# A change to a kernel

A Trainium2 kernel in Tile. Each change is traced through the code before it is run; then its result is given, and at the end why.

## The reference

~~~python
import numpy as np
import jax
import jax.numpy as jnp
def _softmax(x, axis=-1):
    return jax.nn.softmax(x, axis=axis)
def _gelu(x):
    return jax.nn.gelu(x, approximate=True)
def _silu(x):
    return jax.nn.silu(x)
def _sigmoid(x):
    return jax.nn.sigmoid(x)
def _layernorm(x, axis=-1, eps=1e-05):
    m = jnp.mean(x, axis=axis, keepdims=True)
    v = jnp.var(x, axis=axis, keepdims=True)
    return (x - m) / jnp.sqrt(v + eps)
def _scatter_add(tgt, idx, src, axis=0):
    return tgt.at[idx].add(src)
def _segment_sum(src, seg, n):
    return jax.ops.segment_sum(src, seg, n)
kernel_name = 'mk_prb_d1_jaxref_r2_013e1a'
def setup_inputs(seed: int=0):
    np.random.seed(seed)
    _w = jnp.asarray
    def _L0_attn_setup():
        import jax, jax.numpy as jnp
        import numpy as np
        H = 2048
        D = H // 4
        key = jax.random.key(seed)
        k1, k2, k3, k4, k5 = jax.random.split(key, 5)
        x = jax.random.normal(k1, (4, 2048, H), dtype=jnp.float32)
        s_in = 1.0 / np.sqrt(H)
        Wqkv = jax.random.normal(k2, (H, 3 * D), dtype=jnp.float32) * s_in
        bqkv = jax.random.normal(k3, (3 * D,), dtype=jnp.float32) * 0.01
        Wo = jax.random.normal(k4, (D, H), dtype=jnp.float32) * (1.0 / np.sqrt(D))
        bo = jax.random.normal(k5, (H,), dtype=jnp.float32) * 0.01
        return {'x': x, 'Wqkv': Wqkv, 'bqkv': bqkv, 'Wo': Wo, 'bo': bo}
    _L0_attn_in = _L0_attn_setup()
    def _L0_ffn_setup():
        import jax, jax.numpy as jnp
        import numpy as np
        IN_F = 2048
        OUT_F = 2048
        RANK = 8
        NUM_EXPERTS = 64
        TOP_K = 16
        ROUTER_DIM = 16
        ALPHA = 32
        SCALING = ALPHA / TOP_K
        BOTTLENECK = NUM_EXPERTS * RANK
        key = jax.random.key(seed)
        ks = jax.random.split(key, 5)
        x = jax.random.normal(ks[0], (4, 2048, IN_F), dtype=jnp.float32)
        bound_a = float(np.sqrt(6.0 / IN_F))
        A_w = jax.random.uniform(ks[1], (BOTTLENECK, IN_F), jnp.float32, -bound_a, bound_a)
        B_w = jax.random.normal(ks[2], (OUT_F, BOTTLENECK), dtype=jnp.float32) * 0.02
        Wq_w = jax.random.normal(ks[3], (ROUTER_DIM, IN_F), dtype=jnp.float32) * 0.02
        keys = jax.random.normal(ks[4], (NUM_EXPERTS, ROUTER_DIM), dtype=jnp.float32) * 0.01
        return {'x': x, 'A_w': A_w, 'B_w': B_w, 'Wq_w': Wq_w, 'keys': keys}
    _L0_ffn_in = _L0_ffn_setup()
    _d = {'L0_attn_x': _L0_attn_in['x'], 'L0_attn_Wqkv': _L0_attn_in['Wqkv'], 'L0_attn_bqkv': _L0_attn_in['bqkv'], 'L0_attn_Wo': _L0_attn_in['Wo'], 'L0_attn_bo': _L0_attn_in['bo'], 'L0_ffn_A_w': _L0_ffn_in['A_w'], 'L0_ffn_B_w': _L0_ffn_in['B_w'], 'L0_ffn_Wq_w': _L0_ffn_in['Wq_w'], 'L0_ffn_keys': _L0_ffn_in['keys']}
    _x0 = _d['L0_attn_x']
    _d['L0_attn_x'] = jax.random.normal(jax.random.fold_in(jax.random.key(seed), 1), (2, 2048, 2048), dtype=_x0.dtype)
    del _x0
    return _d
def reference(L0_attn_x, L0_attn_Wqkv, L0_attn_bqkv, L0_attn_Wo, L0_attn_bo, L0_ffn_A_w, L0_ffn_B_w, L0_ffn_Wq_w, L0_ffn_keys):
    def _L0_attn_ref(x, Wqkv, bqkv, Wo, bo):
        import jax, jax.numpy as jnp
        import numpy as np
        H = 2048
        D = H // 4
        B, S, C = x.shape
        d = C // 4
        qkv = jnp.einsum('bsc,cf->bsf', x, Wqkv) + bqkv
        qkv = qkv.reshape(B, S, 3, d)
        q, k, v = (qkv[:, :, 0], qkv[:, :, 1], qkv[:, :, 2])
        scale = 1.0 / jnp.sqrt(jnp.float32(d)).astype(x.dtype)
        attn = jnp.einsum('bqd,bkd->bqk', q, k) * scale
        attn = jax.nn.softmax(attn, axis=-1)
        out = jnp.einsum('bqk,bkd->bqd', attn, v)
        return jnp.einsum('bqd,dc->bqc', out, Wo) + bo
    def _L0_ffn_ref(x, A_w, B_w, Wq_w, keys):
        import jax, jax.numpy as jnp
        import numpy as np
        IN_F = 2048
        OUT_F = 2048
        RANK = 8
        NUM_EXPERTS = 64
        TOP_K = 16
        ROUTER_DIM = 16
        ALPHA = 32
        SCALING = ALPHA / TOP_K
        BOTTLENECK = NUM_EXPERTS * RANK
        q = jnp.einsum('bsd,rd->bsr', x, Wq_w)
        scores = jnp.einsum('bsr,er->bse', q, keys)
        top_vals, top_idx = jax.lax.top_k(scores, TOP_K)
        top_w = jax.nn.softmax(top_vals, axis=-1)
        gate = jnp.sum(jax.nn.one_hot(top_idx, NUM_EXPERTS, dtype=top_w.dtype) * top_w[..., None], axis=-2)
        z = jnp.einsum('bsd,nd->bsn', x, A_w)
        z = z.reshape(*z.shape[:-1], NUM_EXPERTS, RANK)
        z_gated = (z * gate[..., None]).reshape(*z.shape[:-2], BOTTLENECK)
        out = jnp.einsum('bsn,on->bso', z_gated, B_w) * SCALING
        return out
    x = L0_attn_x
    xn = _layernorm(x, axis=-1)
    x = x + _L0_attn_ref(xn, L0_attn_Wqkv, L0_attn_bqkv, L0_attn_Wo, L0_attn_bo) + _L0_ffn_ref(xn, L0_ffn_A_w, L0_ffn_B_w, L0_ffn_Wq_w, L0_ffn_keys)
    return x
_drawn_inputs = setup_inputs
def setup_inputs(seed=0):
    import zlib
    import numpy as np
    out = dict(_drawn_inputs(seed))
    spreads = {}
    factors = {'L0_attn_bqkv': 5.802, 'L0_attn_bo': 5.737}
    for name, (base, spread) in spreads.items():
        noise = np.random.default_rng([zlib.crc32(name.encode()), seed]).standard_normal(out[name].shape)
        drawn = base * np.exp(spread * noise) if base else spread * noise
        out[name] = jnp.asarray(drawn.astype(out[name].dtype))
    for name, factor in factors.items():
        out[name] = (out[name] * factor).astype(out[name].dtype)
    return out
~~~

## The kernel

This version passes the check below. Lines that stand in the diff are not repeated here, as marked.

~~~python
from contextlib import ExitStack
import concourse.bass as bass
import concourse.tile as tile
from concourse import mybir
from concourse.masks import make_identity
from concourse._compat import with_exitstack
F32 = mybir.dt.float32
FR = mybir.dt.float32r
AF = mybir.ActivationFunctionType
ALU = mybir.AluOpType
AX = mybir.AxisListType
PSUM = bass.MemoryType.PSUM
DRAM = bass.MemoryType.DRAM
P = 128
C = 2048
NCH = C // P
D = 512
ND = D // P
NE = 64
RANK = 8
RD = 16
TOPK = 16
T = 512
NT = T // P
VH = (D + RD) // 2
EPS = 1e-5
SCALE = 1.0 / (512.0 ** 0.5)
LOW = -3.0e38
# ... lines 29 to 60 stand in the diff
    k_d = [scratch(f"k_d{i}_", ND) for i in range(NB)]
# ... lines 62 to 383 stand in the diff
    from concourse.bass_utils import run_bass_kernel_spmd
    x = np.ascontiguousarray(inputs["L0_attn_x"]).reshape(-1, C)
    ntok = x.shape[0]
    wqkv = np.asarray(inputs["L0_attn_Wqkv"])
    bqkv = np.asarray(inputs["L0_attn_bqkv"])
    a_t = np.asarray(inputs["L0_ffn_A_w"]).T
    b_t = np.asarray(inputs["L0_ffn_B_w"]).T
    wq_t = np.asarray(inputs["L0_ffn_Wq_w"]).T
    stat = np.concatenate([wqkv[:, : 2 * D], a_t], axis=1)
    stat = stat.reshape(NCH, P, 3 * ND, P).transpose(2, 1, 0, 3)
    vr = np.concatenate([wqkv[:, 2 * D :], wq_t], axis=1)
    vr = vr.reshape(NCH, P, 2, VH).transpose(2, 1, 0, 3)
    ob = np.concatenate([np.asarray(inputs["L0_attn_Wo"]), b_t], axis=0)
    ob = ob.reshape(2 * ND, P, C // T, T).transpose(2, 1, 0, 3)
    data = {
        "x": x,
        "xT": x.T,
        "wst": stat,
        "wvr": vr,
        "wob": ob,
        "bqk": bqkv[: 2 * D].reshape(2 * ND, P).T,
        "bv": bqkv[2 * D :].reshape(1, D),
        "bo": np.asarray(inputs["L0_attn_bo"]).reshape(1, C),
        "keysT": np.asarray(inputs["L0_ffn_keys"]).T,
    }
    data = {f"in_{k}": np.ascontiguousarray(v) for k, v in data.items()}
    nc = bacc.Bacc("TRN2", target_bir_lowering=False, num_devices=1)
    args = [nc.dram_tensor(k, v.shape, mybir.dt.from_np(v.dtype), kind="ExternalInput").ap() for k, v in data.items()]
    args.append(nc.dram_tensor("out_y", (ntok, C), F32, kind="ExternalOutput").ap())
    with tile.TileContext(nc) as tc:
        attn_ffn_kernel(tc, *args)
    r = run_bass_kernel_spmd(nc, [data], core_ids=[0])
    return np.asarray(r.results[0]["out_y"]).reshape(np.asarray(inputs["L0_attn_x"]).shape)
~~~

## The check

Each version is built for the chip and then run in the instruction-level simulator with its race detector on. The run must end, and the outputs must be finite and agree with the reference within bounds. A version can fail by a data race, a semaphore race, a deadlock, NaN or inf, wrong values, a read of memory that it has not written, or a refusal by the build. The simulator fills memory that was never written with NaN and refuses most reads of bytes that still belong to an earlier tile. Tile gives a tile its slot at its first write; tiles of one tag take their slots in the order in which the code first writes them, while other ready work may be reordered; a deadlock over slots is found when the kernel is built. The race detector takes semaphore waits and drains, with what follows from them, as order. Queue order serves between TensorE's matmuls and transposes, except in the row-tile case below; on another engine it does not order a compute instruction's write after an earlier compute instruction's read, whatever the distance. It also counts as data races, when nothing orders them, two engines on one PSUM bank and 32-partition quadrant, reads included; two matmuls from different row tiles of one tiling mode into one bank and quadrant; and two Pool instructions in which different Q7 cores both read or both write the same 16 partitions, the cores being counted from each operand's start partition. A wait on an engine's compute instruction covers its earlier compute instructions. Most reads of SBUF or PSUM bytes last written under another tensor's name are refused, padding included.

## Change 1, to the kernel above

~~~diff
--- before.py
+++ after.py
@@ -29,32 +29,47 @@
 LAG = 19
 def raw(ap):
     return ap.bitcast(F32)
+class Ring:
+    def __init__(self, pool, *tags):
+        self.pool, self.tags, self.n = pool, tags, 0
+    def __call__(self, shape, dtype, name):
+        t = self.tags[self.n % len(self.tags)]
+        self.n += 1
+        return self.pool.tile(shape, dtype, name=name, tag=t, bufs=1)
+PASSES = ((1, 0), (0, 1), (0, 0))
 @with_exitstack
 def attn_ffn_kernel(ctx: ExitStack, tc, x, xT, wst, wvr, wob, bqk, bv, bo, keysT, out):
     nc = tc.nc
     NTOK = x.shape[0]
     SEQ = 2048
     NB = NTOK // T
-    NBATCH = NTOK // SEQ
     BPB = SEQ // T
     NK = SEQ // P
+    KC = 2 * ND
+    NN = C // T
     dram = ctx.enter_context(tc.tile_pool(name="scratch", bufs=1, space=DRAM))
     const = ctx.enter_context(tc.tile_pool(name="const", bufs=1))
+    sb = ctx.enter_context(tc.tile_pool(name="sb", bufs=1))
     psum = ctx.enter_context(tc.tile_pool(name="psum", bufs=1, space=PSUM))
+    def big(*js):
+        return Ring(sb, *(f"B{j}" for j in js))
+    def half(*js):
+        return Ring(sb, *(f"H{j}" for j in js))
     def acc():
         return psum.tile([P, T], F32, name="acc", tag="acc", bufs=7)
     def misc(shape=None):
         return psum.tile(shape or [P, T], F32, name="misc", tag="misc", bufs=1)
     ident = const.tile([P, P], F32, name="ident")
     make_identity(nc, ident)
-    ones = const.tile([P, P], F32, name="ones")
-    nc.vector.memset(ones, 1.0)
-    bqk_sb = const.tile([P, 2 * ND], F32, name="bqk_sb")
-    nc.sync.dma_start(bqk_sb, bqk)
+    nhalf = const.tile([P, NT], F32, name="nhalf")
+    nc.gpsimd.memset(nhalf, -0.5)
     def split_hi(hi, src):
         nc.scalar.copy(hi, src)
     def split_lo(lo, src, hi):
         nc.vector.tensor_tensor(lo, src, raw(hi), ALU.subtract)
+    def product(ps, st, mv, first, last):
+        for n, (a_, b_) in enumerate(PASSES):
+            nc.tensor.matmul(ps, st(a_), mv(b_), start=first and n == 0, stop=last and n == 2)
     def scratch(name, n):
         return [dram.tile([P, 2, T], F32, name=f"{name}{j}") for j in range(n)]
     q_d = [scratch(f"q_d{i}_", ND) for i in range(NB)]
@@ -62,322 +77,504 @@
     v_d = [scratch(f"v_d{i}_", NT) for i in range(NB)]
     z_d = [scratch(f"z_d{i}_", ND) for i in range(NB)]
     o_d = [scratch(f"o_d{i}_", ND) for i in range(NB)]
-    with ExitStack() as a:
-        pool = lambda name: a.enter_context(tc.tile_pool(name=name, bufs=1, reuse_waits="tile"))
-        pa = pool("proj")
-        bv_bc = pa.tile([P, D], F32, name="bv_bc")
+    pending = []
+    def store(dst, src):
+        pending.append((dst, src))
+    def flush():
+        for dst, src in pending:
+            nc.sync.dma_start(dst, src)
+        pending.clear()
+    r_xh = big(*range(22))
+    r_xs = big(22, 23, 24)
+    r_mb = big(25, 26)
+    r_ev = big(27, 28, 29, 30, 31)
+    r_wh = big(32, 33, 34, 35, 36, 37, 38, 39)
+    r_xc = half(0, 1, 2, 3)
+    r_g = half(4, 5, 6, 7)
+    r_ws = half(8, 9, 10, 11)
+    r_zt = half(12)
+    r_gT = half(13)
+    r_vt = half(14, 15)
+    r_sc = half(16)
+    r_wk = half(17)
+    r_qT = half(18)
+    bv_bc = half(19)([P, D], F32, "bv_bc")
+    kblk = half(20)([P, NT, NE], F32, "kblk")
+    bqk_sb = const.tile([P, 2 * ND], F32, name="bqk_sb")
+    def constants():
+        nc.sync.dma_start(bqk_sb, bqk)
         nc.sync.dma_start(bv_bc, bv.to_broadcast([P, D]))
-        kblk = pa.tile([P, NT, NE], F32, name="kblk")
         nc.gpsimd.memset(kblk, 0.0)
         for t in range(NT):
             nc.sync.dma_start(kblk[32 * t : 32 * t + RD, t, :], keysT)
-        nhalf = pa.tile([P, NT], F32, name="nhalf")
-        nc.gpsimd.memset(nhalf, -0.5)
-        def stats(i):
-            mv = pa.tile([P, NT, 2], F32, name="mv", bufs=2)
+    def rstd(dst, var, n):
+        ve = const.tile([P, NT], F32, name="ve", bufs=2)
+        nc.vector.tensor_scalar(ve[:, :n], var, EPS, None, ALU.add)
+        nc.gpsimd.tensor_tensor(dst, ve[:, :n], nhalf[:, :n], ALU.pow)
+    def row_stats(mv, xs, parts, st):
+        for xt in xs:
+            for h in range(xt.shape[1] // 512):
+                nc.vector.bn_stats(st[:, parts, :], xt[:, h * 512 : (h + 1) * 512])
+                parts += 1
+        if parts == 4:
+            nc.vector.bn_aggr(mv, st)
+        return parts
+    def stats(i):
+        mv = const.tile([P, NT, 2], F32, name="mv", bufs=2)
+        for t in range(NT):
+            st = const.tile([P, 4, 6], F32, name="st6", bufs=2)
+            parts = 0
+            for c in range(2):
+                xs = r_xs([P, 1024], F32, "xs")
+                r0 = i * T + t * P
+                nc.sync.dma_start(xs, x[r0 : r0 + P, c * 1024 : (c + 1) * 1024])
+                parts = row_stats(mv[:, t, :], [xs], parts, st)
+        mr = const.tile([P, 2, NT], F32, name="mr", bufs=2)
+        nc.vector.tensor_copy(mr[:, 0, :], mv[:, :, 0])
+        rstd(mr[:, 1, :], mv[:, :, 1], NT)
+        pt = misc([2 * NT, P])
+        nc.tensor.transpose(pt, mr.rearrange("p a t -> p (a t)"), ident)
+        ts = const.tile([2 * NT, P], F32, name="ts", bufs=1)
+        nc.scalar.copy(ts, pt)
+        sd = dram.tile([2 * NT, P], F32, name=f"sd{i}")
+        nc.sync.dma_start(sd, ts)
+        mb = r_mb([P, 2, T], F32, "mb")
+        nc.sync.dma_start(
+            mb.rearrange("p a t -> p (a t)"),
+            sd.rearrange("a b -> (a b)").unsqueeze(0).to_broadcast([P, 2 * T]),
+        )
+        return mb
+    def norm(i, mb):
+        xn = []
+        for c in range(NCH):
+            xc = r_xc([P, T], F32, "xc")
+            nc.sync.dma_start(xc, xT[c * P : (c + 1) * P, i * T : (i + 1) * T])
+            nc.vector.tensor_tensor(xc, xc, mb[:, 0, :], ALU.subtract)
+            nc.vector.tensor_tensor(xc, xc, mb[:, 1, :], ALU.mult)
+            xh = r_xh([P, 2, T], FR, "xh")
+            split_hi(xh[:, 0, :], xc)
+            split_lo(xh[:, 1, :], xc, xh[:, 0, :])
+            xn.append(xh)
+        return xn
+    def weights(src, shape):
+        ws = r_ws([P, *shape], F32, "ws")
+        nc.sync.dma_start(ws, src)
+        wh = r_wh([P, 2, *shape], FR, "wh")
+        split_hi(wh[:, 0], ws)
+        split_lo(wh[:, 1], ws, wh[:, 0])
+        return wh
+    def values_out(i, t, h, vs, qr, ps):
+        w = VH if h == 0 else D - VH
+        sl = slice(h * VH, h * VH + w)
+        vt = r_vt([P, VH], F32, "vt")
+        nc.vector.tensor_tensor(vt[:, :w], ps[:, :w], bv_bc[:, sl], ALU.add)
+        split_hi(vs[:, 0, sl], vt[:, :w])
+        split_lo(vs[:, 1, sl], vt[:, :w], vs[:, 0, sl])
+        if h == 1:
+            nc.scalar.copy(qr[:, t, :RD], ps[:, w:VH])
+            store(v_d[i][t], raw(vs))
+    def router_in():
+        qr = const.tile([P, NT, 32], F32, name="qr", bufs=2)
+        nc.gpsimd.memset(qr, 0.0)
+        return qr
+    def values(i, xn):
+        vs = [r_ev([P, 2, D], FR, "vs") for t in range(NT)]
+        qr = router_in()
+        for h in range(2):
+            ps = [acc() for t in range(NT)]
+            for c2 in range(NCH // 2):
+                wh = weights(wvr[h, :, 2 * c2 : 2 * c2 + 2, :], [2, VH])
+                for cc in range(2):
+                    c = 2 * c2 + cc
+                    for t in range(NT):
+                        sl = slice(t * P, (t + 1) * P)
+                        product(
+                            ps[t][:, :VH], lambda a: xn[c][:, a, sl], lambda b: wh[:, b, cc, :],
+                            c == 0, c == NCH - 1,
+                        )
+            flush()
             for t in range(NT):
-                st = pa.tile([P, 4, 6], F32, name="st", bufs=2)
-                for c in range(2):
-                    xs = pa.tile([P, 1024], F32, name="xs", bufs=3)
-                    r0 = i * T + t * P
-                    nc.sync.dma_start(xs, x[r0 : r0 + P, c * 1024 : (c + 1) * 1024])
-                    for h in range(2):
-                        nc.vector.bn_stats(st[:, 2 * c + h, :], xs[:, h * 512 : (h + 1) * 512])
-                nc.vector.bn_aggr(mv[:, t, :], st)
-            mr = pa.tile([P, 2, NT], F32, name="mr", bufs=2)
-            nc.vector.tensor_copy(mr[:, 0, :], mv[:, :, 0])
-            ve = pa.tile([P, NT], F32, name="ve", bufs=2)
-            nc.vector.tensor_scalar(ve, mv[:, :, 1], EPS, None, ALU.add)
-            nc.gpsimd.tensor_tensor(mr[:, 1, :], ve, nhalf, ALU.pow)
-            pt = misc([2 * NT, P])
-            nc.tensor.transpose(pt, mr.rearrange("p a t -> p (a t)"), ident)
-            ts = pa.tile([2 * NT, P], F32, name="ts", bufs=2)
-            nc.scalar.copy(ts, pt)
-            sd = dram.tile([2 * NT, P], F32, name=f"sd{i}")
-            nc.sync.dma_start(sd, ts)
-            mb = pa.tile([P, 2, T], F32, name="mb", bufs=2)
-            nc.sync.dma_start(
-                mb.rearrange("p a t -> p (a t)"),
-                sd.rearrange("a b -> (a b)").unsqueeze(0).to_broadcast([P, 2 * T]),
+                values_out(i, t, h, vs[t], qr, ps[t])
+        return qr
+    def first_block():
+        xs0 = [r_xs, r_xs, r_xs] + [big(j) for j in range(16, 21)]
+        xn = [r_xh([P, 2, T], FR, "xh") for c in range(NCH)]
+        rows, mv = {}, const.tile([P, NT, 2], F32, name="mv", bufs=2)
+        rs = const.tile([P, NT], F32, name="rs")
+        def load(t, cols):
+            rows[t] = [xs0[2 * t + c]([P, 1024], F32, "xs") for c in range(2)]
+            for c in range(2):
+                for h in range(1024 // cols):
+                    a = h * cols
+                    nc.sync.dma_start(
+                        rows[t][c][:, a : a + cols],
+                        x[t * P : (t + 1) * P, c * 1024 + a : c * 1024 + a + cols],
+                    )
+        def normal(t):
+            st = const.tile([P, 4, 6], F32, name="st6", bufs=2)
+            row_stats(mv[:, t, :], rows[t], 0, st)
+            rstd(rs[:, t : t + 1], mv[:, t, 1:2], 1)
+            for c in range(2):
+                for h in range(2):
+                    v = rows[t][c][:, h * 512 : (h + 1) * 512]
+                    nc.vector.tensor_scalar(
+                        v, v, mv[:, t, 0:1], rs[:, t : t + 1], ALU.subtract, ALU.mult
+                    )
+        def turn(t):
+            sl = slice(t * P, (t + 1) * P)
+            for g in range(NCH // 4):
+                pt = acc()
+                for j in range(4):
+                    c = 4 * g + j
+                    k = (c % 8) * P
+                    nc.tensor.transpose(pt[:, j * P : (j + 1) * P], rows[t][c // 8][:, k : k + P], ident)
+                for j in range(4):
+                    c = 4 * g + j
+                    pj = pt[:, j * P : (j + 1) * P]
+                    split_hi(xn[c][:, 0, sl], pj)
+                    split_lo(xn[c][:, 1, sl], pj, xn[c][:, 0, sl])
+        def pieces(c2):
+            return [weights(wvr[h, :, 2 * c2 : 2 * c2 + 2, :], [2, VH]) for h in range(2)]
+        def mul(ps, wh, t, c2):
+            sl = slice(t * P, (t + 1) * P)
+            for cc in range(2):
+                c = 2 * c2 + cc
+                for h in range(2):
+                    product(
+                        ps[t % 2][h][:, :VH], lambda a: xn[c][:, a, sl], lambda b: wh[h][:, b, cc, :],
+                        c == 0, c == NCH - 1,
+                    )
+        N2 = NCH // 2
+        EARLY = 2
+        vs = [r_ev([P, 2, D], FR, "vs") for t in range(NT)]
+        qr = router_in()
+        load(0, 512)
+        normal(0)
+        wh = {}
+        wh[0] = pieces(0)
+        load(1, 1024)
+        turn(0)
+        wh[1] = pieces(1)
+        constants()
+        ps = [[acc() for h in range(2)] for t in range(2)]
+        for c2 in range(EARLY):
+            mul(ps, wh[c2], 0, c2)
+        normal(1)
+        turn(1)
+        for c2 in range(EARLY):
+            mul(ps, wh[c2], 1, c2)
+        load(2, 1024)
+        load(3, 1024)
+        for c2 in range(EARLY, N2):
+            w = pieces(c2)
+            mul(ps, w, 0, c2)
+            mul(ps, w, 1, c2)
+            if c2 in (3, 5):
+                normal(c2 // 2 + 1)
+            if c2 in (5, 7):
+                turn(c2 // 2)
+        for t in range(2):
+            for h in range(2):
+                values_out(0, t, h, vs[t], qr, ps[t][h])
+        ps = [[acc() for h in range(2)] for t in range(2)]
+        for c2 in range(N2):
+            w = pieces(c2)
+            mul(ps, w, 2, c2)
+            mul(ps, w, 3, c2)
+        flush()
+        for t in range(2, 4):
+            for h in range(2):
+                values_out(0, t, h, vs[t], qr, ps[t % 2][h])
+        return xn, qr
+    def router(i, qr):
+        pt = misc([P, P])
+        nc.tensor.transpose(pt, qr.rearrange("p t r -> p (t r)"), ident)
+        qT = r_qT([P, P], F32, "qT")
+        nc.scalar.copy(qT, pt)
+        psc = misc([P, NT, NE])
+        nc.tensor.matmul(
+            psc.rearrange("p t e -> p (t e)"), qT, kblk.rearrange("p t e -> p (t e)"),
+            start=True, stop=True,
+        )
+        sc = r_sc([P, NT, NE], F32, "sc")
+        nc.scalar.copy(sc, psc)
+        wk = r_wk([P, NT, NE], F32, "wk")
+        m8 = const.tile([P, NT, 2, 8], F32, name="m8")
+        for t in range(NT):
+            nc.vector.max(m8[:, t, 0, :], sc[:, t, :])
+            nc.vector.match_replace(wk[:, t, :], m8[:, t, 0, :], sc[:, t, :], LOW)
+            nc.vector.max(m8[:, t, 1, :], wk[:, t, :])
+            nc.vector.match_replace(wk[:, t, :], m8[:, t, 1, :], wk[:, t, :], LOW)
+        nc.vector.tensor_tensor(
+            sc, sc, m8[:, :, 0, 0:1].to_broadcast([P, NT, NE]), ALU.subtract
+        )
+        nc.scalar.activation(sc, sc, AF.Exp)
+        nc.vector.scalar_tensor_tensor(wk, wk, LOW, sc, ALU.is_equal, ALU.mult)
+        sm = const.tile([P, NT], F32, name="sm")
+        nc.vector.tensor_reduce(sm, wk, AX.X, ALU.add)
+        nc.vector.reciprocal(sm, sm)
+        nc.vector.tensor_scalar(sm, sm, 2.0, None, ALU.mult)
+        nc.vector.tensor_tensor(
+            wk, wk, sm.unsqueeze(2).to_broadcast([P, NT, NE]), ALU.mult
+        )
+        return wk
+    def gates(i, wk):
+        pg = misc([NE, T])
+        for t in range(NT):
+            nc.tensor.transpose(pg[:, t * P : (t + 1) * P], wk[:, t, :], ident)
+        gT = r_gT([NE, T], F32, "gT")
+        nc.scalar.copy(gT, pg)
+        gd = dram.tile([NE, RANK, T], F32, name=f"gd{i}")
+        nc.sync.dma_start(gd, gT.unsqueeze(1).to_broadcast([NE, RANK, T]))
+        gx = []
+        gf = gd.rearrange("e r t -> (e r) t")
+        for n in range(ND):
+            g = r_g([P, T], F32, "g")
+            nc.sync.dma_start(g, gf[n * P : (n + 1) * P, :])
+            gx.append(g)
+        return gx
+    def ftile(i, f, xn, gx):
+        ps = acc()
+        for c4 in range(NCH // 4):
+            wh = weights(wst[f, :, 4 * c4 : 4 * c4 + 4, :], [4, P])
+            for cc in range(4):
+                c = 4 * c4 + cc
+                product(
+                    ps, lambda a: wh[:, a, cc, :], lambda b: xn[c][:, b, :], c == 0, c == NCH - 1
+                )
+        flush()
+        ev = r_ev([P, 2, T], FR, "ev")
+        if f < 2 * ND:
+            b = bqk_sb[:, f : f + 1]
+            nc.scalar.activation(ev[:, 0, :], ps, AF.Identity, bias=b)
+            nc.vector.scalar_tensor_tensor(
+                ev[:, 1, :], ps, b, raw(ev[:, 0, :]), ALU.add, ALU.subtract
             )
-            return mb
-        def norm(i, mb):
-            xn = []
-            for c in range(NCH):
-                xc = pa.tile([P, T], F32, name="xc", bufs=4)
-                nc.sync.dma_start(xc, xT[c * P : (c + 1) * P, i * T : (i + 1) * T])
-                nc.vector.tensor_tensor(xc, xc, mb[:, 0, :], ALU.subtract)
-                nc.vector.tensor_tensor(xc, xc, mb[:, 1, :], ALU.mult)
-                xh = pa.tile([P, 2, T], FR, name="xh", bufs=22)
-                split_hi(xh[:, 0, :], xc)
-                split_lo(xh[:, 1, :], xc, xh[:, 0, :])
-                xn.append(xh)
-            return xn
-        def weights(src, shape):
-            n = shape[0] * shape[1]
-            ws = pa.tile([P, *shape], F32, name="ws", tag=f"ws", bufs=4)
-            nc.sync.dma_start(ws, src)
-            wh = pa.tile([P, 2, *shape], FR, name="wh", tag=f"wh", bufs=8)
-            split_hi(wh[:, 0], ws)
-            split_lo(wh[:, 1], ws, wh[:, 0])
-            return wh
-        def values(i, xn):
-            vs = [pa.tile([P, 2, D], FR, name="vs", tag="ev", bufs=5) for t in range(NT)]
-            qr = pa.tile([P, NT, 32], F32, name="qr", bufs=2)
-            nc.gpsimd.memset(qr, 0.0)
-            for h in range(2):
-                ps = [acc() for t in range(NT)]
-                for c2 in range(NCH // 2):
-                    wh = weights(wvr[h, :, 2 * c2 : 2 * c2 + 2, :], [2, VH])
-                    for cc in range(2):
-                        c = 2 * c2 + cc
-                        for t in range(NT):
-                            sl = slice(t * P, (t + 1) * P)
-                            for n, (a_, b_) in enumerate(((1, 0), (0, 1), (0, 0))):
-                                nc.tensor.matmul(
-                                    ps[t][:, :VH], xn[c][:, a_, sl], wh[:, b_, cc, :],
-                                    start=(c == 0 and n == 0), stop=(c == NCH - 1 and n == 2),
-                                )
-                w = VH if h == 0 else D - VH
-                for t in range(NT):
-                    sl = slice(h * VH, h * VH + w)
-                    vt = pa.tile([P, VH], F32, name="vt", bufs=2)
-                    nc.vector.tensor_tensor(vt[:, :w], ps[t][:, :w], bv_bc[:, sl], ALU.add)
-                    split_hi(vs[t][:, 0, sl], vt[:, :w])
-                    split_lo(vs[t][:, 1, sl], vt[:, :w], vs[t][:, 0, sl])
-                    if h == 1:
-                        nc.scalar.copy(qr[:, t, :RD], ps[t][:, w:VH])
-                        nc.sync.dma_start(v_d[i][t], raw(vs[t]))
-            return qr
-        def router(i, qr):
-            pt = misc([P, P])
-            nc.tensor.transpose(pt, qr.rearrange("p t r -> p (t r)"), ident)
-            qT = pa.tile([P, P], F32, name="qT", bufs=1)
-            nc.scalar.copy(qT, pt)
-            psc = misc([P, NT, NE])
-            nc.tensor.matmul(
-                psc.rearrange("p t e -> p (t e)"), qT, kblk.rearrange("p t e -> p (t e)"),
-                start=True, stop=True,
+            dst = (q_d if f < ND else k_d)[i][f % ND]
+        else:
+            zt = r_zt([P, T], F32, "zt")
+            nc.vector.tensor_tensor(zt, ps, gx[f - 2 * ND], ALU.mult)
+            split_hi(ev[:, 0, :], zt)
+            split_lo(ev[:, 1, :], zt, ev[:, 0, :])
+            dst = z_d[i][f - 2 * ND]
+        store(dst, raw(ev))
+    NSTEP = NB * NK
+    kt, qt, S, pt_, M, L, av = {}, {}, {}, {}, {}, {}, {}
+    def load_k(b, kb):
+        for dc in range(ND):
+            t = r_kt([P, 2, T], FR, "kt")
+            nc.sync.dma_start(raw(t), k_d[b * BPB + kb][dc])
+            kt[b, kb, dc] = t
+    def load_q(blk):
+        for dc in range(ND):
+            t = r_qt([P, 2, T], FR, "qt")
+            nc.sync.dma_start(raw(t), q_d[blk][dc])
+            qt[blk, dc] = t
+    xn, qr = first_block()
+    for i in range(NB):
+        if i:
+            qr = values(i, xn)
+        wk = router(i, qr)
+        last = i == NB - 1
+        if last:
+            n = r_xh.n
+            spare = [(n + j) % 22 for j in range(6)]
+            used = [(n + 6 + j) % 22 for j in range(16)]
+            r_kt = big(*spare[:4], *spare[4:], *used[:10])
+            r_qt = big(22, 23, 24, 25, 26, *used[10:13])
+            rest = used[13:]
+            load_q(0)
+            load_k(0, 0)
+        nxt = gx = None
+        for f in range(3 * ND):
+            if f == 1:
+                gx = gates(i, wk)
+            if f == 4 and not last:
+                mb = stats(i + 1)
+            if f == 3 * ND - 1 and not last:
+                nxt = norm(i + 1, mb)
+            ftile(i, f, xn, gx)
+        xn = nxt
+    r_st = half(0, 1, 2, 3, 19, 20, 14, 15, 16, 17)
+    r_sp = big(*rest, 30, 31)
+    r_M = half(8, 9)
+    r_mw = half(10)
+    r_mbc = half(11)
+    r_L = half(4, 5)
+    r_rl = half(6)
+    r_ot = half(7, 12)
+    r_oh = big(27, 28, 29)
+    r_ph = big(32, 33, 34, 35)
+    r_vt = big(36, 37, 38, 39)
+    ones = const.tile([P, P], F32, name="ones")
+    nc.vector.memset(ones, 1.0)
+    onesr = const.tile([P, P], FR, name="onesr")
+    nc.scalar.copy(onesr, ones)
+    def score(s):
+        blk, k = divmod(s, NK)
+        b = blk // BPB
+        ps = acc()
+        sl = slice((k % NT) * P, (k % NT + 1) * P)
+        for dc in range(ND):
+            product(
+                ps, lambda a: kt[b, k // NT, dc][:, a, sl], lambda c: qt[blk, dc][:, c, :],
+                dc == 0, dc == ND - 1,
             )
-            sc = pa.tile([P, NT, NE], F32, name="sc", bufs=1)
-            nc.scalar.copy(sc, psc)
-            wk = pa.tile([P, NT, NE], F32, name="wk", bufs=1)
-            m8 = pa.tile([P, NT, 2, 8], F32, name="m8", bufs=1)
+        e = s % 20
+        if e < 10:
+            st = r_st([P, T], F32, "st")
+        elif e % 2 == 0:
+            S[s + 1] = r_sp([P, 2, T], F32, "sp")
+            st = S[s + 1][:, 0, :]
+        else:
+            st = S[s][:, 1, :]
+        nc.scalar.copy(st, ps)
+        S[s] = st
+        if k == 1:
+            M[blk] = r_M([P, T], F32, "M")
+            nc.vector.tensor_tensor(M[blk], S[s - 1], st, ALU.max)
+        elif k > 1:
+            nc.vector.tensor_tensor(M[blk], M[blk], st, ALU.max)
+    def maxes(blk):
+        pm = misc([P, NT, P])
+        for j in range(NT):
+            nc.tensor.transpose(pm[:, j, :], M[blk][:, j * P : (j + 1) * P], ident)
+        mx = const.tile([P, NT], F32, name="mx", bufs=2)
+        nc.vector.tensor_reduce(mx, pm, AX.X, ALU.max)
+        mw = r_mw([P, NT, P], F32, "mw")
+        nc.vector.tensor_copy(mw, mx.unsqueeze(2).to_broadcast([P, NT, P]))
+        M[blk] = mw
+    def spread(blk):
+        pm = misc()
+        for j in range(NT):
+            nc.tensor.transpose(pm[:, j * P : (j + 1) * P], M[blk][:, j, :], ident)
+        M[blk] = r_mbc([P, T], F32, "mbc")
+        nc.scalar.copy(M[blk], pm)
+    def soft(s):
+        blk, k = divmod(s, NK)
+        st = S[s]
+        nc.vector.tensor_tensor(st, st, M[blk], ALU.subtract)
+        nc.scalar.activation(st, st, AF.Exp, scale=SCALE)
+        ph = r_ph([P, 2, T], FR, "ph")
+        split_hi(ph[:, 0, :], st)
+        split_lo(ph[:, 1, :], st, ph[:, 0, :])
+        pt_[s] = ph
+        if k == 1:
+            L[blk] = r_L([P, T], F32, "L")
+            nc.vector.tensor_tensor(L[blk], S[s - 1], st, ALU.add)
+        elif k > 1:
+            nc.vector.tensor_tensor(L[blk], L[blk], st, ALU.add)
+    def weigh(s):
+        blk, k = divmod(s, NK)
+        b = blk // BPB
+        if k == 0:
+            av[blk] = [acc() for d in range(ND)]
+        vt = r_vt([P, 2, D], FR, "vt")
+        nc.sync.dma_start(raw(vt), v_d[b * BPB + k // NT][k % NT])
+        if k == NK - 1:
+            pl = misc()
+            nc.tensor.matmul(pl, ones, L[blk], start=True, stop=True)
+            rl = r_rl([P, T], F32, "rl")
+            nc.vector.reciprocal(rl, pl)
+        ph = pt_[s]
+        for d in range(ND):
+            sl = slice(d * P, (d + 1) * P)
+            product(
+                av[blk][d], lambda a: vt[:, a, sl], lambda c: ph[:, c, :], k == 0, k == NK - 1
+            )
+        if k == NK - 1:
+            for d in range(ND):
+                ot = r_ot([P, T], F32, "ot")
+                nc.vector.tensor_tensor(ot, av[blk][d], rl, ALU.mult)
+                oh = r_oh([P, 2, T], FR, "oh")
+                split_hi(oh[:, 0, :], ot)
+                split_lo(oh[:, 1, :], ot, oh[:, 0, :])
+                nc.sync.dma_start(o_d[blk][d], raw(oh))
+    r_wo = half(8, 9, 10)
+    r_bo = half(16, 17, 18, 13)
+    r_xo = half(4, 0, 1, 2, 3)
+    r_wb, r_oz = None, None
+    wb, oz, bo_bc = {}, {}, []
+    def load_wb(n, c):
+        ws = r_wo([P, T], F32, "wo")
+        nc.sync.dma_start(ws, wob[n, :, c, :])
+        w = r_wb([P, 2, T], FR, "wb")
+        split_hi(w[:, 0, :], ws)
+        split_lo(w[:, 1, :], ws, w[:, 0, :])
+        wb[n, c] = w
+    def load_oz(i, c):
+        src = (o_d if c < ND else z_d)[i][c % ND]
+        j = r_oz[0] % 12
+        r_oz[0] += 1
+        if j < 8:
+            t = r_oz[1]([P, 2, T], FR, "oz")
+            nc.sync.dma_start(raw(t), src)
+            oz[i, c] = (t[:, 0, :], t[:, 1, :])
+        else:
+            t = [r_oz[2]([P, T], FR, "ozh") for a in range(2)]
+            for a in range(2):
+                nc.sync.dma_start(raw(t[a]), src[:, a, :])
+            oz[i, c] = t
+    def load_bo():
+        for n in range(NN):
+            t = r_bo([P, T], F32, "bo_bc")
+            nc.sync.dma_start(t, bo[:, n * T : (n + 1) * T].to_broadcast([P, T]))
+            bo_bc.append(t)
+    corder = list(range(ND, KC)) + list(range(ND))
+    load_k(0, 1)
+    flush()
+    for kb in range(2, BPB):
+        load_k(0, kb)
+    for s in range(NSTEP + LAG):
+        blk, k = divmod(s, NK)
+        if s < NSTEP:
+            score(s)
+            if k == 3 and blk + 1 < NB:
+                load_q(blk + 1)
+            if blk % BPB == BPB - 1 and k % NT == NT - 1 and blk + 1 < NB:
+                load_k(blk // BPB + 1, k // NT)
+        if 1 <= blk <= NB:
+            if k == 0:
+                maxes(blk - 1)
+            if k == 1:
+                spread(blk - 1)
+        if 0 <= s - LAG + 1 < NSTEP:
+            soft(s - LAG + 1)
+        if 0 <= s - LAG < NSTEP:
+            weigh(s - LAG)
+        e = s - NSTEP - 2
+        if e == 0:
+            kq = [int(t[1:]) for t in r_kt.tags + r_qt.tags]
+            r_wb = big(*kq[:8], *kq[16:], *(32 + j for j in range(8)), *rest, 30, 31, 27, 28, 29)
+            r_oz = [0, big(*kq[8:16]), half(14, 15, 19, 20, 5, 6, 7, 12)]
+        if 0 <= e < KC:
+            load_wb(0, corder[e])
+            load_oz(0, corder[e])
+            if e == 1:
+                load_bo()
+    for i in range(NB):
+        if i:
+            for c in corder:
+                load_oz(i, c)
+        for n in range(NN):
+            ns = slice(n * T, (n + 1) * T)
+            if i == 0 and n:
+                for c in corder:
+                    load_wb(n, c)
             for t in range(NT):
-                nc.vector.max(m8[:, t, 0, :], sc[:, t, :])
-                nc.vector.match_replace(wk[:, t, :], m8[:, t, 0, :], sc[:, t, :], LOW)
-                nc.vector.max(m8[:, t, 1, :], wk[:, t, :])
-                nc.vector.match_replace(wk[:, t, :], m8[:, t, 1, :], wk[:, t, :], LOW)
-            nc.vector.tensor_tensor(
-                sc, sc, m8[:, :, 0, 0:1].to_broadcast([P, NT, NE]), ALU.subtract
-            )
-            nc.scalar.activation(sc, sc, AF.Exp)
-            nc.vector.scalar_tensor_tensor(wk, wk, LOW, sc, ALU.is_equal, ALU.mult)
-            sm = pa.tile([P, NT], F32, name="sm", bufs=1)
-            nc.vector.tensor_reduce(sm, wk, AX.X, ALU.add)
-            nc.vector.reciprocal(sm, sm)
-            nc.vector.tensor_scalar(sm, sm, 2.0, None, ALU.mult)
-            nc.vector.tensor_tensor(
-                wk, wk, sm.unsqueeze(2).to_broadcast([P, NT, NE]), ALU.mult
-            )
-            pg = misc([NE, T])
-            for t in range(NT):
-                nc.tensor.transpose(pg[:, t * P : (t + 1) * P], wk[:, t, :], ident)
-            gT = pa.tile([NE, T], F32, name="gT", bufs=1)
-            nc.scalar.copy(gT, pg)
-            gd = dram.tile([NE, RANK, T], F32, name=f"gd{i}")
-            nc.sync.dma_start(gd, gT.unsqueeze(1).to_broadcast([NE, RANK, T]))
-            gx = []
-            gf = gd.rearrange("e r t -> (e r) t")
-            for n in range(ND):
-                g = pa.tile([P, T], F32, name="g", bufs=4)
-                nc.sync.dma_start(g, gf[n * P : (n + 1) * P, :])
-                gx.append(g)
-            return gx
-        def ftile(i, f, xn, gx):
-            ps = acc()
-            for c4 in range(NCH // 4):
-                wh = weights(wst[f, :, 4 * c4 : 4 * c4 + 4, :], [4, P])
-                for cc in range(4):
-                    c = 4 * c4 + cc
-                    for n, (a_, b_) in enumerate(((1, 0), (0, 1), (0, 0))):
-                        nc.tensor.matmul(
-                            ps, wh[:, a_, cc, :], xn[c][:, b_, :],
-                            start=(c == 0 and n == 0), stop=(c == NCH - 1 and n == 2),
-                        )
-            ev = pa.tile([P, 2, T], FR, name="ev", tag="ev", bufs=5)
-            if f < 2 * ND:
-                b = bqk_sb[:, f : f + 1]
-                nc.scalar.activation(ev[:, 0, :], ps, AF.Identity, bias=b)
-                nc.vector.scalar_tensor_tensor(
-                    ev[:, 1, :], ps, b, raw(ev[:, 0, :]), ALU.add, ALU.subtract
-                )
-                dst = (q_d if f < ND else k_d)[i][f % ND]
-            else:
-                zt = pa.tile([P, T], F32, name="zt", bufs=1)
-                nc.vector.tensor_tensor(zt, ps, gx[f - 2 * ND], ALU.mult)
-                split_hi(ev[:, 0, :], zt)
-                split_lo(ev[:, 1, :], zt, ev[:, 0, :])
-                dst = z_d[i][f - 2 * ND]
-            nc.sync.dma_start(dst, raw(ev))
-        mb = stats(0)
-        xn = norm(0, mb)
-        for i in range(NB):
-            qr = values(i, xn)
-            gx = router(i, qr)
-            nxt = None
-            for f in range(3 * ND):
-                if f == 4 and i + 1 < NB:
-                    mb = stats(i + 1)
-                if f == 3 * ND - 1 and i + 1 < NB:
-                    nxt = norm(i + 1, mb)
-                ftile(i, f, xn, gx)
-            xn = nxt
-    with ExitStack() as a:
-        pb = a.enter_context(tc.tile_pool(name="attn", bufs=1, reuse_waits="tile"))
-        NSTEP = NB * NK
-        kt, qt, S, pt_, rl, mbc, M, L, av = {}, {}, {}, {}, {}, {}, {}, {}, {}
-        def load_k(b, kb):
-            for dc in range(ND):
-                t = pb.tile([P, 2, T], FR, name="kt", bufs=16)
-                nc.sync.dma_start(raw(t), k_d[b * BPB + kb][dc])
-                kt[b, kb, dc] = t
-        def load_q(blk):
-            for dc in range(ND):
-                t = pb.tile([P, 2, T], FR, name="qt", bufs=8)
-                nc.sync.dma_start(raw(t), q_d[blk][dc])
-                qt[blk, dc] = t
-        def score(s):
-            blk, k = divmod(s, NK)
-            b = blk // BPB
-            if k == 0:
-                load_q(blk)
-            if blk % BPB == 0 and k % NT == 0:
-                load_k(b, k // NT)
-            ps = acc()
-            sl = slice((k % NT) * P, (k % NT + 1) * P)
-            for dc in range(ND):
-                for n, (a_, b_) in enumerate(((1, 0), (0, 1), (0, 0))):
-                    nc.tensor.matmul(
-                        ps, kt[b, k // NT, dc][:, a_, sl], qt[blk, dc][:, b_, :],
-                        start=(dc == 0 and n == 0), stop=(dc == ND - 1 and n == 2),
+                sl = slice(t * P, (t + 1) * P)
+                r0 = i * T + t * P
+                xs = r_xo([P, T], F32, "xo")
+                nc.sync.dma_start(xs, x[r0 : r0 + P, ns])
+                nc.vector.tensor_tensor(xs, xs, bo_bc[n], ALU.add)
+                ps = acc()
+                for c in corder:
+                    product(
+                        ps, lambda a: oz[i, c][a][:, sl], lambda b: wb[n, c][:, b, :],
+                        c == corder[0], c == corder[-1],
                     )
-            st = pb.tile([P, T], F32, name="st", bufs=20)
-            nc.scalar.copy(st, ps)
-            S[s] = st
-            if k == 1:
-                M[blk] = pb.tile([P, T], F32, name="M", bufs=2)
-                nc.vector.tensor_tensor(M[blk], S[s - 1], st, ALU.max)
-            elif k > 1:
-                nc.vector.tensor_tensor(M[blk], M[blk], st, ALU.max)
-        def maxes(blk):
-            pm = misc([P, NT, P])
-            for j in range(NT):
-                nc.tensor.transpose(pm[:, j, :], M[blk][:, j * P : (j + 1) * P], ident)
-            mx = pb.tile([P, NT], F32, name="mx", bufs=2)
-            nc.vector.tensor_reduce(mx, pm, AX.X, ALU.max)
-            mw = pb.tile([P, NT, P], F32, name="mw", bufs=1)
-            nc.vector.tensor_copy(mw, mx.unsqueeze(2).to_broadcast([P, NT, P]))
-            M[blk] = mw
-        def spread(blk):
-            pm = misc()
-            for j in range(NT):
-                nc.tensor.transpose(pm[:, j * P : (j + 1) * P], M[blk][:, j, :], ident)
-            mbc[blk] = pb.tile([P, T], F32, name="mbc", bufs=1)
-            nc.scalar.copy(mbc[blk], pm)
-        def soft(s):
-            blk, k = divmod(s, NK)
-            st = S[s]
-            nc.vector.tensor_tensor(st, st, mbc[blk], ALU.subtract)
-            nc.scalar.activation(st, st, AF.Exp, scale=SCALE)
-            ph = pb.tile([P, 2, T], FR, name="ph", bufs=4)
-            split_hi(ph[:, 0, :], st)
-            split_lo(ph[:, 1, :], st, ph[:, 0, :])
-            pt_[s] = ph
-            if k == 1:
-                L[blk] = pb.tile([P, T], F32, name="L", bufs=2)
-                nc.vector.tensor_tensor(L[blk], S[s - 1], st, ALU.add)
-            elif k > 1:
-                nc.vector.tensor_tensor(L[blk], L[blk], st, ALU.add)
-        def weigh(s):
-            blk, k = divmod(s, NK)
-            b = blk // BPB
-            if k == 0:
-                av[blk] = [acc() for d in range(ND)]
-            vt = pb.tile([P, 2, D], FR, name="vt", bufs=4)
-            nc.sync.dma_start(raw(vt), v_d[b * BPB + k // NT][k % NT])
-            if k == NK - 1:
-                pl = misc()
-                nc.tensor.matmul(pl, ones, L[blk], start=True, stop=True)
-                rl = pb.tile([P, T], F32, name="rl", bufs=1)
-                nc.vector.reciprocal(rl, pl)
-            ph = pt_[s]
-            for d in range(ND):
-                sl = slice(d * P, (d + 1) * P)
-                for n, (a_, b_) in enumerate(((1, 0), (0, 1), (0, 0))):
-                    nc.tensor.matmul(
-                        av[blk][d], vt[:, a_, sl], ph[:, b_, :],
-                        start=(k == 0 and n == 0), stop=(k == NK - 1 and n == 2),
-                    )
-            if k == NK - 1:
-                for d in range(ND):
-                    ot = pb.tile([P, T], F32, name="ot", bufs=2)
-                    nc.vector.tensor_tensor(ot, av[blk][d], rl, ALU.mult)
-                    oh = pb.tile([P, 2, T], FR, name="oh", bufs=3)
-                    split_hi(oh[:, 0, :], ot)
-                    split_lo(oh[:, 1, :], ot, oh[:, 0, :])
-                    nc.sync.dma_start(o_d[blk][d], raw(oh))
-        for s in range(NSTEP + LAG):
-            if s < NSTEP:
-                score(s)
-            blk, k = divmod(s, NK)
-            if 1 <= blk <= NB:
-                if k == 0:
-                    maxes(blk - 1)
-                if k == 1:
-                    spread(blk - 1)
-            if 0 <= s - LAG + 1 < NSTEP:
-                soft(s - LAG + 1)
-            if 0 <= s - LAG < NSTEP:
-                weigh(s - LAG)
-    with ExitStack() as a:
-        pc = a.enter_context(tc.tile_pool(name="outp", bufs=1, reuse_waits="tile"))
-        KC = 2 * ND
-        NN = C // T
-        wb = {}
-        bo_bc = pc.tile([P, C], F32, name="bo_bc")
-        nc.sync.dma_start(bo_bc, bo.to_broadcast([P, C]))
-        for i in range(NB):
-            oz = []
-            for c in range(KC):
-                t = pc.tile([P, 2, T], FR, name="oz", bufs=10)
-                nc.sync.dma_start(raw(t), (o_d if c < ND else z_d)[i][c % ND])
-                oz.append(t)
-            for n in range(NN):
-                ns = slice(n * T, (n + 1) * T)
-                if i == 0:
-                    for c in range(KC):
-                        ws = pc.tile([P, T], F32, name="wo", bufs=3)
-                        nc.sync.dma_start(ws, wob[n, :, c, :])
-                        w = pc.tile([P, 2, T], FR, name="wb", bufs=KC * NN)
-                        split_hi(w[:, 0, :], ws)
-                        split_lo(w[:, 1, :], ws, w[:, 0, :])
-                        wb[n, c] = w
-                for t in range(NT):
-                    sl = slice(t * P, (t + 1) * P)
-                    r0 = i * T + t * P
-                    xs = pc.tile([P, T], F32, name="xo", bufs=5)
-                    nc.sync.dma_start(xs, x[r0 : r0 + P, ns])
-                    nc.vector.tensor_tensor(xs, xs, bo_bc[:, ns], ALU.add)
-                    ps = acc()
-                    for c in range(KC):
-                        for m, (a_, b_) in enumerate(((1, 0), (0, 1), (0, 0))):
-                            nc.tensor.matmul(
-                                ps, oz[c][:, a_, sl], wb[n, c][:, b_, :],
-                                start=(c == 0 and m == 0), stop=(c == KC - 1 and m == 2),
-                            )
-                    nc.vector.tensor_tensor(xs, xs, ps, ALU.add)
-                    nc.sync.dma_start(out[r0 : r0 + P, ns], xs)
+                nc.vector.tensor_tensor(xs, xs, ps, ALU.add)
+                nc.sync.dma_start(out[r0 : r0 + P, ns], xs)
 def kernel(**inputs):
     import numpy as np
     import concourse.bacc as bacc
~~~

### Trace

1. Hunks in order.
- Hunk 1: adds `Ring` (one tag per slot, `bufs=1`), `PASSES`, `product`, pool `sb` with tags B0–B39 and H0–H20. `nhalf` moves to `const`.
- Hunk 2, projection: three scoped pools with `reuse_waits="tile"` become `sb`. Stores are deferred by `store`/`flush`. `first_block` is new (PE transposes through `acc`). `gates` splits from `router`. K and Q are loaded early.
- Hunk 2, attention: score tiles on halves and paired bigs, `mbc` kept in `M`, new `load_q`/`load_k` points, `ones`, `onesr`.
- Hunk 2, output: `wb`, `oz`, `bo_bc`, `xo` reuse tags; order `corder`.

2. Does SBUF fit, now that nothing is scoped? Bytes per partition:
- B0–B31: 32 × 4096 = 131072. B32–B39 hold `wh` [2,2,264] = 4224, so 33792.
- H tags: 17 × 2048 = 34816; H8–H11 hold `ws` [2,264] = 2112, so 8448.
- `const`, each tile rounded to 32 B: ident 512, nhalf 32, bqk_sb 32, ve 64, mv 64, st6 192, mr 64, ts 512, qr 1024, rs 32, m8 256, sm 32, ones 512, onesr 512, mx 64 = 3904.
- Total 212032. The Trainium skill, "SBUF — State Buffer", gives about 208 KiB usable, 212992 B. It fits by 960 B; the figure is approximate.

3. `first_block` slots. `xn` takes B0–B15. `xs0[2 * t + c]` gives rows B22, B23 | B24, B16 | B17, B18 | B19, B20, all distinct. `normal(c2 // 2 + 1)` gives t=2 at c2=3 and t=3 at c2=5; `turn(c2 // 2)` gives t=2 at c2=5 and t=3 at c2=7. Each row is loaded, normalised, then turned, and `mul(ps, w, 2, c2)` follows all turns. `wh[0]`, `wh[1]` sit on B32–B35; the ring returns to B32 at c2=4, after their last `mul`.

4. Can `acc` (7 slots) deadlock there? `ps[0]` holds 2 during `turn(1)`; 4 are held during `turn(2)` and `turn(3)`, leaving 3. Each `pt` is freed by its splits, which need only free `xn` slots. The second `ps` set follows `values_out` of the first. No cycle forms.

5. `pt` is read by ScalarE (`split_hi`) and VectorE (`split_lo`) in one bank. Can hi of j+1 overlap lo of j? The Trainium skill, "PSUM — Partial Sum Buffer", warns that reads collide too. All `pj` are slices of one tile, and Tile serialises same-bank pairs of two engines within a tensor. `split_lo` has one PSUM input and writes SBUF, which is legal. The four transposes do not accumulate, so clearing bits harms nothing.

6. First writers. `constants()` writes `bqk_sb`, `bv_bc`, `kblk` before `values_out`, `router`, `ftile`. `rstd` writes and reads only `ve[:, :n]`. `row_stats` calls `bn_aggr` at `parts == 4`, after four `st` rows. `mv[:, t, 0:1]` and `rs[:, t : t + 1]` are both F32 pointer scalars, written in `normal(t)`. `vt[:, :w]` is read as written. `gx` is made at f=1 and read from f=8. `onesr` is written and never read.

7. Is an `ev` slot retaken before its store is traced? `ftile` calls `flush()` before `r_ev`. After block 0 the pending tile is ring index 15 (B27); `values(1)` takes 16–19 (B28–B31) and flushes at h=0. The last tile, index 127 (B29), is flushed after `load_k(0, 1)`, ahead of all `oh` tiles and `z_d` reads.

8. `norm(i + 1)` at f=11: block 1 takes B16–B21, then B0–B9, which wait on the matmuls of `ftile(0, 11)`. Those need `ws`, `wh` and `acc`, none held by `norm`, and ready work may be reordered. The wait resolves.

9. Last block: `r_xh.n` = 128, 128 % 22 = 18. `spare` = 18–21, 0, 1; `used` = 2–17, matching indices 112–127. `load_q(0)` takes B22–B25, last read in `stats(7)` and `norm(7)`. `load_k(0, 0)` takes B18–B21. `load_k(0, 1)` takes B0–B3 after the loop. `r_qt` ends with 12–14 and `rest` = 15–17, so the sets are disjoint.

10. Score tiles. At s=10 `S[11]` is the whole `sp` tile and `S[10]` its half 0; at s=11 `S[s][:, 1, :]` is taken, then `S[11]` is rebound. A pair written at s, s+1 is last read by `soft(s+1)` at trip s+19 and retaken at s+20. The `L` read of `S[s - 1]` happens at k=1, so s−1 is even and the read also falls at +19. `r_st` gets 10 calls per 20 trips on 10 tags.

11. `mbc` has one slot, H11. At trip 33, `spread(1)` is traced before `soft(15)`, which reads `M[0]`. `soft(15)` needs `S[15]`, `M[0]` and a `ph` slot freed by `weigh(11)`, none behind `spread(1)`. The ScalarE copy waits for that read. `M[blk]` becomes `mbc` at k=1, and the first `soft` comes at k=2.

12. Reloads. `load_q(blk + 1)` at k=3 replaces the set of blk−1. At blk=3, k=3, 7, 11, 15, `load_k(1, k // NT)` follows `score(s)`, the last reader of `kt[0, kb]`. Batch 1 first reads them at s=64.

13. Output prefetch, s=130–137, during the softmax tail. `r_wb` has 8+8+8+3+5 = 32 tags. The first 8 `wb` and 8 `oz` land on `kt` tags, last read at s=127. `wo` uses H8–H10: `M[7]` (H9) ends at `maxes(7)`, s=128, and `mw` at s=129. Are H16, H17 still scores at s=131? They are `r_st` entries 8, 9, last filled at s=108, 109 and read by trip 127; s=120–127 use entries 0–7. H18 and H13 ended with `router(7)` and `gates(7)`.

14. After the loop. `xo` (H4, H0–H3), `wb` for n=1–3 and the `ozh` halves are traced after all attention reads. `load_oz`: block 1 has j=8–11 (halves), then 0–3; block 2 has 4–7, then 8–11; block 3 has 0–7. Each block holds 8 distinct values of j and replaces only earlier blocks. `start` falls on c=4 and `stop` on c=3, the ends of `corder`; `PASSES` equals the removed tuple.

15. Removed waits. The pool exits and `reuse_waits` ordered reuse between phases. Reuse now runs through tag release, which depends on all accessors of the earlier tile. What the option changes inside the builder is not printed.

16. Weighing. No certain fault was found. The possible ones, in order met: a space refusal (960 B margin), then a slot deadlock from one-slot tags. The riskiest new access is `load_bo()` onto H16, H17 in mid-attention, closed by `if e < 10: st = r_st(...)` with `e = s % 20`, which leaves those tags idle after s=109. The version is expected to pass.

Verdict before the run: it passes the check (chance of passing: 70 in 100).

### Result

The version passed the check.

## Why change 1 passed

A near version produced NaN or inf:

~~~text
NonfiniteError: z_d7_3_200 has 65536 nan elements, 100%
~~~

From that version to this one:

~~~diff
--- before.py
+++ after.py
@@ -522,5 +522,7 @@
             bo_bc.append(t)
     corder = list(range(ND, KC)) + list(range(ND))
-    for kb in range(1, BPB):
+    load_k(0, 1)
+    flush()
+    for kb in range(2, BPB):
         load_k(0, kb)
     for s in range(NSTEP + LAG):
~~~

The weak place is the deferred store. `store` only appends to `pending`, and the DMA exists only once `flush()` runs. Inside the projection each `values` or `ftile` flushes what came before it, so the last `store(dst, raw(ev))`, from `ftile(7, 11)` with `dst = z_d[i][f - 2 * ND]`, that is `z_d[7][3]`, has no successor. The `flush()` after `load_k(0, 1)` issues it, before any `load_oz`. No later function calls `flush`. The earlier kernel needed no such line: it issued `nc.sync.dma_start(dst, raw(ev))` directly.

The near version lacks that `flush()`, and its message names this tile, `z_d7_3`. The count fits the reader. `load_oz(7, 7)` is call 7 × 8 + 3 = 59, and 59 % 12 = 11 takes the branch that reads `src[:, a, :]`, 128 × 512 = 65536 elements, half of the [128, 2, 512] tile. That reader is likely, since the message does not name it.

The rule comes from the code: every queued store must be issued before its DRAM tile is read. The NaN is the simulator's fill of unwritten memory. On a chip the near version would read whatever that scratch held (not run).

The trace in hindsight. Step 16 is loose where it says H16 and H17 are idle after s=109: they are not refilled after it, yet `soft(108)` and `soft(109)` still use them at trips 126 and 127, as step 13 has it. Step 7 decided it: it followed the last `ev` tile, ring index 127 on B29, to the `flush()` after `load_k(0, 1)`, ahead of the `z_d` reads. It posed this as slot reuse rather than as a store never issued, and step 16 named `load_bo()` as the riskiest place instead. Step 2 (212032 B, recounted) rested on a guessed 32 B rounding and an approximate limit; step 15 rested on unprinted builder behaviour for `reuse_waits`. The result settles both doubts of step 16: the build found space and found no slot deadlock.

To carry over. When stores are queued and issued by the next call's `flush()`, find the last queued store of the loop and check that a flush follows it before its DRAM tile is read.
